# A change to a kernel

A Trainium2 kernel in Tile for eight cores. Each change is traced through the code before it is run; then its result is given, and at the end why.

## The inputs

From the reference program:

~~~python
kernel_name = 'mk_xattn_ffn_d1_seqx_r4_dc12c7'
~~~

The reference program's inputs, by name, type and shape, before any split over the cores:

~~~text
x: bfloat16 [16, 256, 512]
ctx_2048: bfloat16 [16, 256, 512]
L0_xattn_Wq: bfloat16 [512, 2048]
L0_xattn_Wk: bfloat16 [512, 2048]
L0_xattn_Wv: bfloat16 [512, 2048]
L0_xattn_Wo: bfloat16 [2048, 512]
L0_ffn_w_gate: bfloat16 [2048, 512]
L0_ffn_w_up: bfloat16 [2048, 512]
L0_ffn_w_down: bfloat16 [512, 2048]
~~~

## The kernel

This version passes the check below.

~~~python
import concourse.bass as bass
import concourse.tile as tile
from concourse import mybir
AX = ("core_a", "core_b", "hbm")
BF = mybir.dt.bfloat16
F32 = mybir.dt.float32
I32 = mybir.dt.int32
I16 = mybir.dt.int16
ALU = mybir.AluOpType
ACT = mybir.ActivationFunctionType
AXL = mybir.AxisListType
G8 = [list(range(8))]
EPS = 1e-5
def input_shard_spec():
    return {
        "x": (AX, None, None),
        "ctx_2048": (AX, None, None),
        "L0_ffn_w_gate": (AX, None),
        "L0_ffn_w_up": (AX, None),
        "L0_ffn_w_down": (None, AX),
    }
def bc(ap, axis, n):
    a = ap.unsqueeze(axis)
    shp = list(a.shape)
    shp[axis] = n
    return a.broadcast_to(shp)
def kernel(tc, ins, outs):
    nc = tc.nc
    out = outs[0]
    v, s, g, pe = nc.vector, nc.scalar, nc.gpsimd, nc.tensor
    x_d = ins["x"][:, :, :].flatten_outer_dims().rearrange("(t p) d -> p t d", p=128)
    c_d = ins["ctx_2048"][:, :, :].flatten_outer_dims().rearrange("(t p) d -> p t d", p=128)
    wq_d = ins["L0_xattn_Wq"][:, :].rearrange("(c p) n -> p c n", p=128)
    wk_d = ins["L0_xattn_Wk"][:, :].rearrange("(c p) n -> p c n", p=128)
    wv_d = ins["L0_xattn_Wv"][:, :].rearrange("(c p) n -> p c n", p=128)
    wo_d = ins["L0_xattn_Wo"][:, :].rearrange("(c p) n -> p c n", p=128)
    wg_d = ins["L0_ffn_w_gate"][:, :].rearrange("(c p) n -> p c n", p=128)
    wu_d = ins["L0_ffn_w_up"][:, :].rearrange("(c p) n -> p c n", p=128)
    wd_d = ins["L0_ffn_w_down"][:, :].rearrange("(c p) n -> p c n", p=128)
    out_d = out[:, :, :].flatten_outer_dims().rearrange("(r t p) d -> t p r d", r=8, p=128)
    with (
        tc.sbuf_pool(name="const", bufs=1) as K,
        tc.psum_pool(name="ps", bufs=1) as P,
    ):
        A = tc.sbuf_pool(name="attn", bufs=2, reuse_waits="tile")
        W = A.__enter__()
        ident = K.tile([128, 128], BF, name="ident")
        g.memset(ident[:], 0.0)
        g.affine_select(out=ident[:], in_=ident[:], compare_op=ALU.not_equal, fill=1.0, base=0,
                        pattern=[[-1, 128]], channel_multiplier=1)
        eps_pow = K.tile([128, 4], F32, name="negh")
        v.memset(eps_pow[:], -0.5)
        ctx = K.tile([128, 4, 512], BF, name="ctx")
        x = K.tile([128, 4, 512], BF, name="x")
        nc.scalar.dma_start(out=ctx[:], in_=c_d)
        nc.sync.dma_start(out=x[:], in_=x_d)
        wk, wq, wv = ([W.tile([128, 4, 512], BF, name=n, tag=n, bufs=2) for i in range(4)] for n in ("wk", "wq", "wv"))
        wo = K.tile([128, 16, 512], BF, name="wo")
        for i in range(4):
            sl = slice(i * 512, i * 512 + 512)
            nc.sync.dma_start(out=wk[i][:], in_=wk_d[:, :, sl])
            nc.sync.dma_start(out=wq[i][:], in_=wq_d[:, :, sl])
            nc.sync.dma_start(out=wv[i][:], in_=wv_d[:, :, sl])
            if i == 0:
                wraw = {}
                for n, d, shp in (("g", wg_d, [128, 2, 512]), ("u", wu_d, [128, 2, 512]), ("d", wd_d, [128, 4, 256])):
                    wraw[n] = W.tile(shp, BF, name=f"wraw_{n}", bufs=1)
                    nc.sync.dma_start(out=wraw[n][:], in_=d)
        nc.sync.dma_start(out=wo[:], in_=wo_d)
        def transpose_in(src, dst, t):
            tp = P.tile([128, 4, 128], BF, name="tp", tag="tp", bufs=2)
            for c in range(4):
                pe.transpose(tp[:, c, :], src[:, c * 128:(c + 1) * 128], ident[:])
            s.copy(out=dst[:, :, t * 128:(t + 1) * 128], in_=tp[:])
        def layernorm(src, n, mv, rstd):
            for i in range(n):
                st = W.tile([128, 6], F32, name="bnst")
                v.bn_stats(out=st[:], in_=src[i])
                v.bn_aggr(out=mv[:, i, :], in_=st[:])
            ve = W.tile([128, n], F32, name="ve")
            v.tensor_scalar(out=ve[:], in0=mv[:, :, 1], scalar1=EPS, scalar2=None, op0=ALU.add)
            g.tensor_tensor(out=rstd, in0=ve[:], in1=eps_pow[:, 0:n], op=ALU.pow)
        def block_scales(am, nb, tagp):
            e = W.tile([128, nb], F32, name=f"e_{tagp}")
            v.tensor_scalar(out=e[:].bitcast(I32), in0=am.bitcast(I32), scalar1=0x7F800000, scalar2=None,
                            op0=ALU.bitwise_and)
            sc = W.tile([128, nb], F32, name=f"sc_{tagp}")
            v.tensor_scalar(out=sc[:], in0=e[:], scalar1=2.0 ** -125, scalar2=0.25, op0=ALU.max, op1=ALU.mult)
            inv = W.tile([128, nb], F32, name=f"inv_{tagp}")
            v.reciprocal(out=inv[:], in_=sc[:])
            scb = W.tile([128, nb], BF, name=f"scb_{tagp}")
            invb = W.tile([128, nb], BF, name=f"invb_{tagp}")
            v.tensor_copy(out=scb[:], in_=sc[:])
            v.tensor_copy(out=invb[:], in_=inv[:])
            return scb, invb
        def round_mx(y, n, shift, lim, tagp):
            v.tensor_scalar(out=y, in0=y, scalar1=lim, scalar2=-lim, op0=ALU.min, op1=ALU.max)
            a = W.tile([128, n], BF, name=f"a_{tagp}")
            v.tensor_scalar(out=a[:].bitcast(I16), in0=y.bitcast(I16), scalar1=0x7F80, scalar2=None, op0=ALU.bitwise_and)
            v.tensor_scalar(out=a[:], in0=a[:], scalar1=1.0, scalar2=1.5 * 2.0 ** shift, op0=ALU.max, op1=ALU.mult)
            t = W.tile([128, n], F32, name=f"t_{tagp}", bufs=1 if n > 512 else 2)
            g.tensor_tensor(out=t[:], in0=y, in1=a[:], op=ALU.add)
            g.tensor_tensor(out=y, in0=t[:], in1=a[:], op=ALU.subtract)
        cT = K.tile([128, 4, 512], BF, name="cT")
        for t in range(4):
            transpose_in(ctx[:, t, :], cT, t)
        xT = K.tile([128, 4, 512], BF, name="xT")
        mv1 = K.tile([128, 4, 2], F32, name="mv1")
        rs1 = K.tile([128, 4], F32, name="rs1")
        layernorm([x[:, t, :] for t in range(4)], 4, mv1, rs1[:])
        for t in range(4):
            xn = W.tile([128, 512], BF, name="xn")
            v.tensor_scalar(out=xn[:], in0=x[:, t, :], scalar1=mv1[:, t, 0:1], scalar2=rs1[:, t:t + 1],
                            op0=ALU.subtract, op1=ALU.mult)
            transpose_in(xn, xT, t)
        oT = K.tile([128, 16, 512], BF, name="oT")
        def project(i):
            kT = W.tile([128, 4, 512], BF, name="kT")
            qT = W.tile([128, 4, 512], BF, name="qT")
            vv = W.tile([128, 4, 512], BF, name="vv")
            for h in range(4):
                pk = P.tile([128, 512], F32, name="mm", tag="mm", bufs=4)
                for c in range(4):
                    pe.matmul(pk[:], lhsT=wk[i][:, c, h * 128:(h + 1) * 128], rhs=cT[:, c, :], start=c == 0, stop=c == 3)
                s.copy(out=kT[:, h, :], in_=pk[:])
                pq = P.tile([128, 512], F32, name="mm", tag="mm", bufs=4)
                for c in range(4):
                    pe.matmul(pq[:], lhsT=wq[i][:, c, h * 128:(h + 1) * 128], rhs=xT[:, c, :], start=c == 0, stop=c == 3)
                v.tensor_scalar(out=qT[:, h, :], in0=pq[:], scalar1=128.0 ** -0.5, scalar2=None, op0=ALU.mult)
            for t in range(4):
                pv = P.tile([128, 512], F32, name="mm", tag="mm", bufs=4)
                for c in range(4):
                    pe.matmul(pv[:], lhsT=cT[:, c, t * 128:(t + 1) * 128], rhs=wv[i][:, c, :], start=c == 0, stop=c == 3)
                (s.copy if t % 2 else v.tensor_copy)(out=vv[:, t, :], in_=pv[:])
            return kT, qT, vv
        def attend(i, kqv):
            kT, qT, vv = kqv
            for b in range(2):
                for hh in range(2):
                    po = P.tile([128, 2, 256], F32, name="po", tag="po", bufs=1)
                    for h2 in range(2):
                        h = hh * 2 + h2
                        ps = P.tile([128, 2, 256], F32, name="mm", tag="mm", bufs=4)
                        for qt in range(2):
                            pe.matmul(ps[:, qt, :], lhsT=qT[:, h, b * 256 + qt * 128:b * 256 + qt * 128 + 128],
                                      rhs=kT[:, h, b * 256:(b + 1) * 256], start=True, stop=True)
                        nm = W.tile([128, 2], F32, name="nm", bufs=4)
                        v.tensor_reduce(out=nm[:], in_=ps[:], axis=AXL.X, op=ALU.max, negate=True)
                        pp = W.tile([128, 2, 256], BF, name="pp", bufs=3)
                        sm = W.tile([128, 2], F32, name="sm", bufs=4)
                        for qt in range(2):
                            s.activation(out=pp[:, qt, :], in_=ps[:, qt, :], func=ACT.Exp, bias=nm[:, qt:qt + 1],
                                         accum_out=sm[:, qt:qt + 1])
                        rc = W.tile([128, 2], F32, name="rc", bufs=4)
                        v.reciprocal(out=rc[:], in_=sm[:])
                        pt = P.tile([128, 2, 256], BF, name="tp", tag="tp", bufs=2)
                        for qt in range(2):
                            g.tensor_scalar(out=pp[:, qt, :], in0=pp[:, qt, :], scalar1=rc[:, qt:qt + 1], scalar2=1.0,
                                            op0=ALU.mult, op1=ALU.mult)
                            for kt in range(2):
                                pe.transpose(pt[:, kt, qt * 128:(qt + 1) * 128], pp[:, qt, kt * 128:(kt + 1) * 128], ident[:])
                        pts = W.tile([128, 2, 256], BF, name="pts", bufs=3)
                        v.tensor_copy(out=pts[:], in_=pt[:])
                        for kt in range(2):
                            pe.matmul(po[:, h2, :], lhsT=vv[:, b * 2 + kt, h * 128:(h + 1) * 128], rhs=pts[:, kt, :],
                                      start=kt == 0, stop=kt == 1)
                    hg = i * 4 + hh * 2
                    s.copy(out=oT[:, hg:hg + 2, b * 256:(b + 1) * 256], in_=po[:])
        wgall = K.tile([128, 8, 4, 256], BF, name="wgall")
        wuall = K.tile([128, 8, 4, 256], BF, name="wuall")
        wdall = K.tile([128, 8, 2, 512], BF, name="wdall")
        def quant_weight(n):
            raw = wraw[n]
            nr, nf = (2, 512) if n != "d" else (4, 256)
            nb = nf // 32
            am = W.tile([128, nr * nb], F32, name="wam")
            v.tensor_reduce(out=am[:].rearrange("p (r b) -> p r b", r=nr),
                            in_=raw[:].rearrange("p r (b j) -> p r b j", j=32), axis=AXL.X, op=ALU.max,
                            apply_absolute_value=True)
            scb, invb = block_scales(am[:], nr * nb, "w")
            y = W.tile([128, 1024], BF, name="wy", bufs=1)
            y4 = y[:].rearrange("p (r j b) -> p r j b", r=nr, j=32)
            for r in range(nr):
                v.tensor_tensor(out=y4[:, r], in0=raw[:, r, :].rearrange("p (b j) -> p j b", j=32),
                                in1=bc(invb[:, r * nb:(r + 1) * nb], 1, 32), op=ALU.mult)
            round_mx(y[:], 1024, 22, 6.0, "w")
            for r in range(nr):
                v.tensor_tensor(out=y4[:, r], in0=y4[:, r], in1=bc(scb[:, r * nb:(r + 1) * nb], 1, 32), op=ALU.mult)
            yf = y[:].rearrange("p (r f) -> p r f", r=nr)
            if n != "d":
                mine = W.tile([128, 4, 256], BF, name=f"mine_{n}", bufs=1)
                for r in range(2):
                    tp = P.tile([128, 4, 128], BF, name="tp", tag="tp", bufs=2)
                    for c in range(4):
                        pe.transpose(tp[:, c, :], yf[:, r, c * 128:(c + 1) * 128], ident[:])
                    for c in range(4):
                        v.tensor_copy(
                            out=mine[:, c, :].rearrange("p (j b) -> p b j", j=32)[:, r * 4:(r + 1) * 4, :],
                            in_=tp[:, c, :].rearrange("p (b j) -> p b j", j=32))
                dst = wgall if n == "g" else wuall
                pat = "R p c i -> S p R c i"
            else:
                mine = W.tile([128, 2, 512], BF, name="mine_d", bufs=1)
                for e in range(2):
                    tp = P.tile([128, 4, 128], BF, name="tp", tag="tp", bufs=2)
                    for c in range(4):
                        pe.transpose(tp[:, c, :], yf[:, c, e * 128:(e + 1) * 128], ident[:])
                    v.tensor_copy(out=mine[:, e, :], in_=tp[:].rearrange("p c i -> p (c i)"))
                dst = wdall
                pat = "R p e i -> S p R e i"
            with tc.collective(replica_groups=G8, shared_outs=[dst[:]], sems=1) as cc:
                inc = cc.remote_dma_broadcast_einops(dst[:], mine[:], remote_sem=cc.sems[0], repeat=pat)
                cc.wait_inc(cc.sems[0], inc, acquire=[dst[:]])
        kqv = project(0)
        for i in range(4):
            nxt = project(i + 1) if i < 3 else None
            attend(i, kqv)
            kqv = nxt
            if i < 3:
                quant_weight("gud"[i])
        A.__exit__(None, None, None)
        B = tc.sbuf_pool(name="ffn", bufs=2, reuse_waits="tile")
        W = B.__enter__()
        x1 = K.tile([128, 4, 512], F32, name="x1")
        xqT = K.tile([128, 4, 512], BF, name="xqT")
        for t in range(4):
            pw = P.tile([128, 512], F32, name="po", tag="po", bufs=1)
            for h in range(16):
                pe.matmul(pw[:], lhsT=oT[:, h, t * 128:(t + 1) * 128], rhs=wo[:, h, :], start=h == 0, stop=h == 15)
            v.tensor_tensor(out=x1[:, t, :], in0=pw[:], in1=x[:, t, :], op=ALU.add)
            mv = W.tile([128, 1, 2], F32, name="mv2")
            rs = W.tile([128, 1], F32, name="rs2")
            layernorm([x1[:, t, :]], 1, mv, rs[:])
            xn = W.tile([128, 512], BF, name="xn2")
            v.tensor_scalar(out=xn[:].rearrange("p (j b) -> p b j", j=32),
                            in0=x1[:, t, :].rearrange("p (b j) -> p b j", j=32), scalar1=mv[:, 0, 0:1], scalar2=rs[:],
                            op0=ALU.subtract, op1=ALU.mult)
            am = W.tile([128, 16], F32, name="xam")
            v.tensor_reduce(out=am[:], in_=xn[:].rearrange("p (j b) -> p b j", j=32), axis=AXL.X, op=ALU.max,
                            apply_absolute_value=True)
            scb, invb = block_scales(am[:], 16, "x")
            xv = xn[:].rearrange("p (j b) -> p j b", j=32)
            v.tensor_tensor(out=xv, in0=xv, in1=bc(invb[:], 1, 32), op=ALU.mult)
            round_mx(xn[:], 512, 20, 7.5, "x")
            v.tensor_tensor(out=xv, in0=xv, in1=bc(scb[:], 1, 32), op=ALU.mult)
            transpose_in(xn, xqT, t)
        for t in range(4):
            pd = P.tile([128, 512], F32, name="pd", tag="pd", bufs=1)
            for q in range(4):
                pg = P.tile([128, 512], F32, name="mm", tag="mm", bufs=4)
                pu = P.tile([128, 512], F32, name="mm", tag="mm", bufs=4)
                for w, p_ in ((wgall, pg), (wuall, pu)):
                    for c in range(4):
                        pe.matmul(p_[:], lhsT=xqT[:, c, t * 128:(t + 1) * 128], rhs=w[:, 2 * q:2 * q + 2, c, :],
                                  start=c == 0, stop=c == 3)
                sg = W.tile([128, 512], F32, name="sg")
                s.activation(out=sg[:], in_=pg[:], func=ACT.Silu)
                y = W.tile([128, 512], BF, name="iy", bufs=3)
                v.tensor_tensor(out=y[:], in0=pu[:], in1=sg[:], op=ALU.mult)
                am = W.tile([128, 16], F32, name="iam")
                v.tensor_reduce(out=am[:].rearrange("p (s b) -> p s b", s=2),
                                in_=y[:].rearrange("p (s j b) -> p s b j", s=2, j=32), axis=AXL.X, op=ALU.max,
                                apply_absolute_value=True)
                scb, invb = block_scales(am[:], 16, "i")
                y4 = y[:].rearrange("p (s j b) -> p s j b", s=2, j=32)
                v.tensor_tensor(out=y4, in0=y4, in1=bc(invb[:].rearrange("p (s b) -> p s b", s=2), 2, 32), op=ALU.mult)
                round_mx(y[:], 512, 20, 7.5, "i")
                v.tensor_tensor(out=y4, in0=y4, in1=bc(scb[:].rearrange("p (s b) -> p s b", s=2), 2, 32), op=ALU.mult)
                tp = P.tile([128, 4, 128], BF, name="tp", tag="tp", bufs=2)
                for c in range(4):
                    pe.transpose(tp[:, c, :], y[:, c * 128:(c + 1) * 128], ident[:])
                iT = W.tile([128, 4, 128], BF, name="iT", bufs=3)
                s.copy(out=iT[:], in_=tp[:])
                for c in range(4):
                    pe.matmul(pd[:], lhsT=iT[:, c, :], rhs=wdall[:, 2 * q + c // 2, c % 2, :],
                              start=q == 0 and c == 0, stop=q == 3 and c == 3)
            om = W.tile([128, 512], BF, name="om")
            v.tensor_tensor(out=om[:], in0=pd[:], in1=x1[:, t, :], op=ALU.add)
            ev = W.tile([128, 8, 512], BF, name="ev")
            with tc.collective(replica_groups=G8, shared_outs=[ev[:]], sems=1) as cc:
                inc = cc.remote_dma_broadcast_einops(ev[:], om[:], remote_sem=cc.sems[0], repeat="R p d -> S p R d")
                cc.wait_inc(cc.sems[0], inc, acquire=[ev[:]])
            nc.sync.dma_start(out=out_d[t], in_=ev[:])
        B.__exit__(None, None, None)
~~~

## The check

Each version is built for the chip and then run in the instruction-level simulator with its race detector on. The run must end, and the outputs must be finite and agree with the reference within bounds. A version can fail by a data race, a semaphore race, a deadlock, NaN or inf, wrong values, a read of memory that it has not written, or a refusal by the build. The simulator fills memory that was never written with NaN and refuses most reads of bytes that still belong to an earlier tile. Tile gives a tile its slot at its first write; tiles of one tag take their slots in the order in which the code first writes them, while other ready work may be reordered; a deadlock over slots is found when the kernel is built. The race detector takes semaphore waits and drains, with what follows from them, as order. Queue order serves between TensorE's matmuls and transposes, except in the row-tile case below; on another engine it does not order a compute instruction's write after an earlier compute instruction's read, whatever the distance. It also counts as data races, when nothing orders them, two engines on one PSUM bank and 32-partition quadrant, reads included; two matmuls from different row tiles of one tiling mode into one bank and quadrant; and two Pool instructions in which different Q7 cores both read or both write the same 16 partitions, the cores being counted from each operand's start partition. A wait on an engine's compute instruction covers its earlier compute instructions. Most reads of SBUF or PSUM bytes last written under another tensor's name are refused, padding included.

## Change 1, to the kernel above

~~~diff
--- before.py
+++ after.py
@@ -40,8 +40,10 @@
     out_d = out[:, :, :].flatten_outer_dims().rearrange("(r t p) d -> t p r d", r=8, p=128)
     with (
         tc.sbuf_pool(name="const", bufs=1) as K,
-        tc.psum_pool(name="ps", bufs=1) as P,
+        tc.manual_schedule(engines={mybir.EngineType.PE}),
     ):
+        PA = tc.psum_pool(name="psa", bufs=1)
+        P = PA.__enter__()
         A = tc.sbuf_pool(name="attn", bufs=2, reuse_waits="tile")
         W = A.__enter__()
         ident = K.tile([128, 128], BF, name="ident")
@@ -81,17 +83,13 @@
             v.tensor_scalar(out=ve[:], in0=mv[:, :, 1], scalar1=EPS, scalar2=None, op0=ALU.add)
             g.tensor_tensor(out=rstd, in0=ve[:], in1=eps_pow[:, 0:n], op=ALU.pow)
         def block_scales(am, nb, tagp):
-            e = W.tile([128, nb], F32, name=f"e_{tagp}")
-            v.tensor_scalar(out=e[:].bitcast(I32), in0=am.bitcast(I32), scalar1=0x7F800000, scalar2=None,
-                            op0=ALU.bitwise_and)
-            sc = W.tile([128, nb], F32, name=f"sc_{tagp}")
-            v.tensor_scalar(out=sc[:], in0=e[:], scalar1=2.0 ** -125, scalar2=0.25, op0=ALU.max, op1=ALU.mult)
-            inv = W.tile([128, nb], F32, name=f"inv_{tagp}")
-            v.reciprocal(out=inv[:], in_=sc[:])
+            e = W.tile([128, nb], I16, name=f"e_{tagp}")
+            v.tensor_scalar(out=e[:], in0=am.bitcast(I16), scalar1=0x7F80, scalar2=None, op0=ALU.bitwise_and)
             scb = W.tile([128, nb], BF, name=f"scb_{tagp}")
+            v.tensor_scalar(out=scb[:].bitcast(I16), in0=e[:], scalar1=256, scalar2=256, op0=ALU.max, op1=ALU.subtract)
             invb = W.tile([128, nb], BF, name=f"invb_{tagp}")
-            v.tensor_copy(out=scb[:], in_=sc[:])
-            v.tensor_copy(out=invb[:], in_=inv[:])
+            v.tensor_scalar(out=invb[:].bitcast(I16), in0=scb[:].bitcast(I16), scalar1=-1, scalar2=32512,
+                            op0=ALU.mult, op1=ALU.add)
             return scb, invb
         def round_mx(y, n, shift, lim, tagp):
             v.tensor_scalar(out=y, in0=y, scalar1=lim, scalar2=-lim, op0=ALU.min, op1=ALU.max)
@@ -108,64 +106,74 @@
         mv1 = K.tile([128, 4, 2], F32, name="mv1")
         rs1 = K.tile([128, 4], F32, name="rs1")
         layernorm([x[:, t, :] for t in range(4)], 4, mv1, rs1[:])
+        xns = []
         for t in range(4):
-            xn = W.tile([128, 512], BF, name="xn")
+            xn = W.tile([128, 512], BF, name="xn", bufs=4)
             v.tensor_scalar(out=xn[:], in0=x[:, t, :], scalar1=mv1[:, t, 0:1], scalar2=rs1[:, t:t + 1],
                             op0=ALU.subtract, op1=ALU.mult)
-            transpose_in(xn, xT, t)
+            xns.append(xn)
         oT = K.tile([128, 16, 512], BF, name="oT")
-        def project(i):
+        def proj_items(i):
             kT = W.tile([128, 4, 512], BF, name="kT")
             qT = W.tile([128, 4, 512], BF, name="qT")
             vv = W.tile([128, 4, 512], BF, name="vv")
-            for h in range(4):
-                pk = P.tile([128, 512], F32, name="mm", tag="mm", bufs=4)
-                for c in range(4):
-                    pe.matmul(pk[:], lhsT=wk[i][:, c, h * 128:(h + 1) * 128], rhs=cT[:, c, :], start=c == 0, stop=c == 3)
-                s.copy(out=kT[:, h, :], in_=pk[:])
-                pq = P.tile([128, 512], F32, name="mm", tag="mm", bufs=4)
-                for c in range(4):
-                    pe.matmul(pq[:], lhsT=wq[i][:, c, h * 128:(h + 1) * 128], rhs=xT[:, c, :], start=c == 0, stop=c == 3)
-                v.tensor_scalar(out=qT[:, h, :], in0=pq[:], scalar1=128.0 ** -0.5, scalar2=None, op0=ALU.mult)
-            for t in range(4):
-                pv = P.tile([128, 512], F32, name="mm", tag="mm", bufs=4)
-                for c in range(4):
-                    pe.matmul(pv[:], lhsT=cT[:, c, t * 128:(t + 1) * 128], rhs=wv[i][:, c, :], start=c == 0, stop=c == 3)
-                (s.copy if t % 2 else v.tensor_copy)(out=vv[:, t, :], in_=pv[:])
-            return kT, qT, vv
-        def attend(i, kqv):
-            kT, qT, vv = kqv
-            for b in range(2):
-                for hh in range(2):
-                    po = P.tile([128, 2, 256], F32, name="po", tag="po", bufs=1)
-                    for h2 in range(2):
-                        h = hh * 2 + h2
-                        ps = P.tile([128, 2, 256], F32, name="mm", tag="mm", bufs=4)
-                        for qt in range(2):
-                            pe.matmul(ps[:, qt, :], lhsT=qT[:, h, b * 256 + qt * 128:b * 256 + qt * 128 + 128],
-                                      rhs=kT[:, h, b * 256:(b + 1) * 256], start=True, stop=True)
-                        nm = W.tile([128, 2], F32, name="nm", bufs=4)
-                        v.tensor_reduce(out=nm[:], in_=ps[:], axis=AXL.X, op=ALU.max, negate=True)
-                        pp = W.tile([128, 2, 256], BF, name="pp", bufs=3)
-                        sm = W.tile([128, 2], F32, name="sm", bufs=4)
-                        for qt in range(2):
-                            s.activation(out=pp[:, qt, :], in_=ps[:, qt, :], func=ACT.Exp, bias=nm[:, qt:qt + 1],
-                                         accum_out=sm[:, qt:qt + 1])
-                        rc = W.tile([128, 2], F32, name="rc", bufs=4)
-                        v.reciprocal(out=rc[:], in_=sm[:])
-                        pt = P.tile([128, 2, 256], BF, name="tp", tag="tp", bufs=2)
-                        for qt in range(2):
-                            g.tensor_scalar(out=pp[:, qt, :], in0=pp[:, qt, :], scalar1=rc[:, qt:qt + 1], scalar2=1.0,
-                                            op0=ALU.mult, op1=ALU.mult)
-                            for kt in range(2):
-                                pe.transpose(pt[:, kt, qt * 128:(qt + 1) * 128], pp[:, qt, kt * 128:(kt + 1) * 128], ident[:])
-                        pts = W.tile([128, 2, 256], BF, name="pts", bufs=3)
-                        v.tensor_copy(out=pts[:], in_=pt[:])
-                        for kt in range(2):
-                            pe.matmul(po[:, h2, :], lhsT=vv[:, b * 2 + kt, h * 128:(h + 1) * 128], rhs=pts[:, kt, :],
-                                      start=kt == 0, stop=kt == 1)
-                    hg = i * 4 + hh * 2
-                    s.copy(out=oT[:, hg:hg + 2, b * 256:(b + 1) * 256], in_=po[:])
+            def kq(w, src, dst, h, sc):
+                def f():
+                    p_ = P.tile([128, 512], F32, name="mm", tag="mm", bufs=2)
+                    for c in range(4):
+                        pe.matmul(p_[:], lhsT=w[:, c, h * 128:(h + 1) * 128], rhs=src[:, c, :], start=c == 0, stop=c == 3)
+                    s.mul(out=dst[:, h, :], in_=p_[:], mul=sc)
+                return f
+            def vf(t):
+                def f():
+                    p_ = P.tile([128, 512], F32, name="mm", tag="mm", bufs=2)
+                    for c in range(4):
+                        pe.matmul(p_[:], lhsT=cT[:, c, t * 128:(t + 1) * 128], rhs=wv[i][:, c, :], start=c == 0, stop=c == 3)
+                    s.copy(out=vv[:, t, :], in_=p_[:])
+                return f
+            k = [kq(wk[i], cT, kT, h, 1.0) for h in range(4)]
+            q = [kq(wq[i], xT, qT, h, 128.0 ** -0.5) for h in range(4)]
+            w = [vf(t) for t in range(4)]
+            return (kT, qT, vv), k, q, w
+        class Unit:
+            pass
+        def stage_s(u):
+            kT, qT, vv = kqv[u.i]
+            ps = P.tile([128, 2, 256], F32, name="s", tag="s", bufs=3)
+            for qt in range(2):
+                pe.matmul(ps[:, qt, :], lhsT=qT[:, u.h, u.b * 256 + qt * 128:u.b * 256 + qt * 128 + 128],
+                          rhs=kT[:, u.h, u.b * 256:(u.b + 1) * 256], start=True, stop=True)
+            nm = W.tile([128, 2], F32, name="nm", bufs=4)
+            v.tensor_reduce(out=nm[:], in_=ps[:], axis=AXL.X, op=ALU.max, negate=True)
+            u.pp = W.tile([128, 2, 256], BF, name="pp", bufs=4)
+            sm = W.tile([128, 2], F32, name="sm", bufs=4)
+            for qt in range(2):
+                s.activation(out=u.pp[:, qt, :], in_=ps[:, qt, :], func=ACT.Exp, bias=nm[:, qt:qt + 1],
+                             accum_out=sm[:, qt:qt + 1])
+            rc = W.tile([128, 2], F32, name="rc", bufs=4)
+            v.reciprocal(out=rc[:], in_=sm[:])
+            for qt in range(2):
+                g.tensor_scalar(out=u.pp[:, qt, :], in0=u.pp[:, qt, :], scalar1=rc[:, qt:qt + 1], scalar2=1.0,
+                                op0=ALU.mult, op1=ALU.mult)
+        def stage_t(u):
+            pt = P.tile([128, 2, 256], BF, name="tp", tag="tp", bufs=2)
+            for qt in range(2):
+                for kt in range(2):
+                    pe.transpose(pt[:, kt, qt * 128:(qt + 1) * 128], u.pp[:, qt, kt * 128:(kt + 1) * 128], ident[:])
+            u.pts = W.tile([128, 2, 256], BF, name="pts", bufs=3)
+            v.tensor_copy(out=u.pts[:], in_=pt[:])
+        po_cur = [None]
+        def stage_v(u):
+            vv = kqv[u.i][2]
+            if u.h % 2 == 0:
+                po_cur[0] = P.tile([128, 2, 256], F32, name="po", tag="po", bufs=1)
+            po = po_cur[0]
+            for kt in range(2):
+                pe.matmul(po[:, u.h % 2, :], lhsT=vv[:, u.b * 2 + kt, u.h * 128:(u.h + 1) * 128], rhs=u.pts[:, kt, :],
+                          start=kt == 0, stop=kt == 1)
+            if u.h % 2:
+                hg = u.i * 4 + u.h - 1
+                s.copy(out=oT[:, hg:hg + 2, u.b * 256:(u.b + 1) * 256], in_=po[:])
         wgall = K.tile([128, 8, 4, 256], BF, name="wgall")
         wuall = K.tile([128, 8, 4, 256], BF, name="wuall")
         wdall = K.tile([128, 8, 2, 512], BF, name="wdall")
@@ -173,12 +181,12 @@
             raw = wraw[n]
             nr, nf = (2, 512) if n != "d" else (4, 256)
             nb = nf // 32
-            am = W.tile([128, nr * nb], F32, name="wam")
+            am = W.tile([128, nr * nb], BF, name="wam")
             v.tensor_reduce(out=am[:].rearrange("p (r b) -> p r b", r=nr),
                             in_=raw[:].rearrange("p r (b j) -> p r b j", j=32), axis=AXL.X, op=ALU.max,
                             apply_absolute_value=True)
             scb, invb = block_scales(am[:], nr * nb, "w")
-            y = W.tile([128, 1024], BF, name="wy", bufs=1)
+            y = W.tile([128, 1024], BF, name="wy", bufs=3)
             y4 = y[:].rearrange("p (r j b) -> p r j b", r=nr, j=32)
             for r in range(nr):
                 v.tensor_tensor(out=y4[:, r], in0=raw[:, r, :].rearrange("p (b j) -> p j b", j=32),
@@ -189,7 +197,7 @@
             yf = y[:].rearrange("p (r f) -> p r f", r=nr)
             if n != "d":
                 mine = W.tile([128, 4, 256], BF, name=f"mine_{n}", bufs=1)
-                for r in range(2):
+                def tr(r):
                     tp = P.tile([128, 4, 128], BF, name="tp", tag="tp", bufs=2)
                     for c in range(4):
                         pe.transpose(tp[:, c, :], yf[:, r, c * 128:(c + 1) * 128], ident[:])
@@ -201,41 +209,36 @@
                 pat = "R p c i -> S p R c i"
             else:
                 mine = W.tile([128, 2, 512], BF, name="mine_d", bufs=1)
-                for e in range(2):
+                def tr(e):
                     tp = P.tile([128, 4, 128], BF, name="tp", tag="tp", bufs=2)
                     for c in range(4):
                         pe.transpose(tp[:, c, :], yf[:, c, e * 128:(e + 1) * 128], ident[:])
                     v.tensor_copy(out=mine[:, e, :], in_=tp[:].rearrange("p c i -> p (c i)"))
                 dst = wdall
                 pat = "R p e i -> S p R e i"
-            with tc.collective(replica_groups=G8, shared_outs=[dst[:]], sems=1) as cc:
-                inc = cc.remote_dma_broadcast_einops(dst[:], mine[:], remote_sem=cc.sems[0], repeat=pat)
-                cc.wait_inc(cc.sems[0], inc, acquire=[dst[:]])
-        kqv = project(0)
-        for i in range(4):
-            nxt = project(i + 1) if i < 3 else None
-            attend(i, kqv)
-            kqv = nxt
-            if i < 3:
-                quant_weight("gud"[i])
-        A.__exit__(None, None, None)
-        B = tc.sbuf_pool(name="ffn", bufs=2, reuse_waits="tile")
-        W = B.__enter__()
+            def send():
+                with tc.collective(replica_groups=G8, shared_outs=[dst[:]], sems=1) as cc:
+                    inc = cc.remote_dma_broadcast_einops(dst[:], mine[:], remote_sem=cc.sems[0], repeat=pat)
+                    cc.wait_inc(cc.sems[0], inc, acquire=[dst[:]])
+            return [lambda: tr(0), lambda: (tr(1), send())]
         x1 = K.tile([128, 4, 512], F32, name="x1")
         xqT = K.tile([128, 4, 512], BF, name="xqT")
-        for t in range(4):
-            pw = P.tile([128, 512], F32, name="po", tag="po", bufs=1)
-            for h in range(16):
-                pe.matmul(pw[:], lhsT=oT[:, h, t * 128:(t + 1) * 128], rhs=wo[:, h, :], start=h == 0, stop=h == 15)
-            v.tensor_tensor(out=x1[:, t, :], in0=pw[:], in1=x[:, t, :], op=ALU.add)
+        pws = {}
+        def wo_part(t, hs):
+            if t not in pws:
+                pws[t] = P.tile([128, 512], F32, name="mm", tag="mm", bufs=2)
+            for h in hs:
+                pe.matmul(pws[t][:], lhsT=oT[:, h, t * 128:(t + 1) * 128], rhs=wo[:, h, :], start=h == 0, stop=h == 15)
+        def ln2(t):
+            v.tensor_tensor(out=x1[:, t, :], in0=pws[t][:], in1=x[:, t, :], op=ALU.add)
             mv = W.tile([128, 1, 2], F32, name="mv2")
             rs = W.tile([128, 1], F32, name="rs2")
             layernorm([x1[:, t, :]], 1, mv, rs[:])
-            xn = W.tile([128, 512], BF, name="xn2")
+            xn = K.tile([128, 512], BF, name="xn2", bufs=4)
             v.tensor_scalar(out=xn[:].rearrange("p (j b) -> p b j", j=32),
                             in0=x1[:, t, :].rearrange("p (b j) -> p b j", j=32), scalar1=mv[:, 0, 0:1], scalar2=rs[:],
                             op0=ALU.subtract, op1=ALU.mult)
-            am = W.tile([128, 16], F32, name="xam")
+            am = W.tile([128, 16], BF, name="xam")
             v.tensor_reduce(out=am[:], in_=xn[:].rearrange("p (j b) -> p b j", j=32), axis=AXL.X, op=ALU.max,
                             apply_absolute_value=True)
             scb, invb = block_scales(am[:], 16, "x")
@@ -243,42 +246,123 @@
             v.tensor_tensor(out=xv, in0=xv, in1=bc(invb[:], 1, 32), op=ALU.mult)
             round_mx(xn[:], 512, 20, 7.5, "x")
             v.tensor_tensor(out=xv, in0=xv, in1=bc(scb[:], 1, 32), op=ALU.mult)
-            transpose_in(xn, xqT, t)
+            return xn
+        kqv = {}
+        kqv[0], k, q, w = proj_items(0)
+        k[0](), k[1]()
         for t in range(4):
-            pd = P.tile([128, 512], F32, name="pd", tag="pd", bufs=1)
-            for q in range(4):
-                pg = P.tile([128, 512], F32, name="mm", tag="mm", bufs=4)
-                pu = P.tile([128, 512], F32, name="mm", tag="mm", bufs=4)
-                for w, p_ in ((wgall, pg), (wuall, pu)):
-                    for c in range(4):
-                        pe.matmul(p_[:], lhsT=xqT[:, c, t * 128:(t + 1) * 128], rhs=w[:, 2 * q:2 * q + 2, c, :],
-                                  start=c == 0, stop=c == 3)
-                sg = W.tile([128, 512], F32, name="sg")
-                s.activation(out=sg[:], in_=pg[:], func=ACT.Silu)
-                y = W.tile([128, 512], BF, name="iy", bufs=3)
-                v.tensor_tensor(out=y[:], in0=pu[:], in1=sg[:], op=ALU.mult)
-                am = W.tile([128, 16], F32, name="iam")
-                v.tensor_reduce(out=am[:].rearrange("p (s b) -> p s b", s=2),
-                                in_=y[:].rearrange("p (s j b) -> p s b j", s=2, j=32), axis=AXL.X, op=ALU.max,
-                                apply_absolute_value=True)
-                scb, invb = block_scales(am[:], 16, "i")
-                y4 = y[:].rearrange("p (s j b) -> p s j b", s=2, j=32)
-                v.tensor_tensor(out=y4, in0=y4, in1=bc(invb[:].rearrange("p (s b) -> p s b", s=2), 2, 32), op=ALU.mult)
-                round_mx(y[:], 512, 20, 7.5, "i")
-                v.tensor_tensor(out=y4, in0=y4, in1=bc(scb[:].rearrange("p (s b) -> p s b", s=2), 2, 32), op=ALU.mult)
-                tp = P.tile([128, 4, 128], BF, name="tp", tag="tp", bufs=2)
+            transpose_in(xns[t], xT, t)
+        q[0](), q[1](), w[0](), w[1]()
+        units = []
+        for i in range(4):
+            for b in range(2):
+                for h in range(4):
+                    u = Unit()
+                    u.i, u.b, u.h = i, b, h
+                    units.append(u)
+        fill = [k[2], q[2], k[3], q[3], w[2], w[3]]
+        stage_s(units[0]), stage_s(units[1])
+        wprep = {}
+        for n, u in enumerate(units):
+            if n % 8 == 0 and u.i < 3:
+                kqv[u.i + 1], k, q, w = proj_items(u.i + 1)
+                fill += [k[0], q[0], k[1], q[1], w[0], w[1], k[2], q[2], k[3], q[3], w[2], w[3]]
+                wprep["gud"[u.i]] = quant_weight("gud"[u.i])
+            if n == 24:
+                fill += [lambda hs=hs, t=t: wo_part(t, hs) for hs in (range(0, 4), range(4, 8), range(8, 12)) for t in (0, 1)]
+            if n + 2 < 32:
+                stage_s(units[n + 2])
+            left = 8 - n % 8
+            take = -(-len(fill) // left)
+            for _ in range(take // 2 + take % 2):
+                fill.pop(0)()
+            stage_t(u)
+            for _ in range(take // 2):
+                fill.pop(0)()
+            if n in (10, 11):
+                wprep["g"].pop(0)()
+            if n in (15, 16):
+                wprep["u"].pop(0)()
+            if n in (21, 22):
+                wprep["d"].pop(0)()
+            stage_v(u)
+            if n == 29:
+                wo_part(0, range(12, 16)), wo_part(1, range(12, 16))
+        xn2 = {}
+        xn2[0] = ln2(0)
+        xn2[1] = ln2(1)
+        wo_part(2, range(16))
+        xn2[2] = ln2(2)
+        wo_part(3, range(16))
+        xn2[3] = ln2(3)
+        transpose_in(xn2[0], xqT, 0)
+        transpose_in(xn2[1], xqT, 1)
+        A.__exit__(None, None, None)
+        PA.__exit__(None, None, None)
+        PB = tc.psum_pool(name="psb", bufs=1, reuse_waits="tile")
+        P = PB.__enter__()
+        B = tc.sbuf_pool(name="ffn", bufs=2, reuse_waits="tile")
+        W = B.__enter__()
+        ys = {}
+        its = {}
+        pds = {}
+        def ffn_g(n):
+            t, q = divmod(n, 4)
+            pg = P.tile([128, 512], F32, name="gu", tag="gu", bufs=4)
+            pu = P.tile([128, 512], F32, name="gu", tag="gu", bufs=4)
+            for w, p_ in ((wgall, pg), (wuall, pu)):
                 for c in range(4):
-                    pe.transpose(tp[:, c, :], y[:, c * 128:(c + 1) * 128], ident[:])
-                iT = W.tile([128, 4, 128], BF, name="iT", bufs=3)
-                s.copy(out=iT[:], in_=tp[:])
-                for c in range(4):
-                    pe.matmul(pd[:], lhsT=iT[:, c, :], rhs=wdall[:, 2 * q + c // 2, c % 2, :],
-                              start=q == 0 and c == 0, stop=q == 3 and c == 3)
-            om = W.tile([128, 512], BF, name="om")
-            v.tensor_tensor(out=om[:], in0=pd[:], in1=x1[:, t, :], op=ALU.add)
-            ev = W.tile([128, 8, 512], BF, name="ev")
-            with tc.collective(replica_groups=G8, shared_outs=[ev[:]], sems=1) as cc:
-                inc = cc.remote_dma_broadcast_einops(ev[:], om[:], remote_sem=cc.sems[0], repeat="R p d -> S p R d")
-                cc.wait_inc(cc.sems[0], inc, acquire=[ev[:]])
-            nc.sync.dma_start(out=out_d[t], in_=ev[:])
+                    pe.matmul(p_[:], lhsT=xqT[:, c, t * 128:(t + 1) * 128], rhs=w[:, 2 * q:2 * q + 2, c, :],
+                              start=c == 0, stop=c == 3)
+            sg = W.tile([128, 512], F32, name="sg", bufs=3)
+            s.activation(out=sg[:], in_=pg[:], func=ACT.Silu)
+            y = W.tile([128, 512], BF, name="iy", bufs=5)
+            v.tensor_tensor(out=y[:], in0=pu[:], in1=sg[:], op=ALU.mult)
+            am = W.tile([128, 16], BF, name="iam", bufs=4)
+            v.tensor_reduce(out=am[:].rearrange("p (s b) -> p s b", s=2),
+                            in_=y[:].rearrange("p (s j b) -> p s b j", s=2, j=32), axis=AXL.X, op=ALU.max,
+                            apply_absolute_value=True)
+            scb, invb = block_scales(am[:], 16, "i")
+            y4 = y[:].rearrange("p (s j b) -> p s j b", s=2, j=32)
+            v.tensor_tensor(out=y4, in0=y4, in1=bc(invb[:].rearrange("p (s b) -> p s b", s=2), 2, 32), op=ALU.mult)
+            round_mx(y[:], 512, 20, 7.5, "i")
+            v.tensor_tensor(out=y4, in0=y4, in1=bc(scb[:].rearrange("p (s b) -> p s b", s=2), 2, 32), op=ALU.mult)
+            ys[n] = y
+        def ffn_t(n):
+            tp = P.tile([128, 4, 128], BF, name="tp", tag="tp", bufs=2)
+            for c in range(4):
+                pe.transpose(tp[:, c, :], ys[n][:, c * 128:(c + 1) * 128], ident[:])
+            its[n] = W.tile([128, 4, 128], BF, name="iT", bufs=3)
+            s.copy(out=its[n][:], in_=tp[:])
+        def ffn_d(n):
+            t, q = divmod(n, 4)
+            if q == 0:
+                pds[t] = P.tile([128, 512], F32, name="pd", tag="pd", bufs=2)
+            for c in range(4):
+                pe.matmul(pds[t][:], lhsT=its[n][:, c, :], rhs=wdall[:, 2 * q + c // 2, c % 2, :],
+                          start=q == 0 and c == 0, stop=q == 3 and c == 3)
+            if q == 3:
+                nsp = 2 if t == 3 else 1
+                wd = 512 // nsp
+                for e in range(nsp):
+                    sl = slice(e * wd, e * wd + wd)
+                    om = W.tile([128, wd], BF, name="om", tag="om", bufs=3)
+                    v.tensor_tensor(out=om[:], in0=pds[t][:, sl], in1=x1[:, t, sl], op=ALU.add)
+                    ev = W.tile([128, 8, wd], BF, name="ev", tag="ev", bufs=3)
+                    with tc.collective(replica_groups=G8, shared_outs=[ev[:]], sems=1) as cc:
+                        inc = cc.remote_dma_broadcast_einops(ev[:], om[:], remote_sem=cc.sems[0], repeat="R p d -> S p R d")
+                        cc.wait_inc(cc.sems[0], inc, acquire=[ev[:]])
+                    nc.sync.dma_start(out=out_d[t][:, :, sl], in_=ev[:])
+        ffn_g(0), ffn_g(1)
+        transpose_in(xn2[2], xqT, 2)
+        ffn_g(2)
+        transpose_in(xn2[3], xqT, 3)
+        for n in range(17):
+            if n + 3 < 16:
+                ffn_g(n + 3)
+            if n < 16:
+                ffn_t(n)
+            if n >= 1:
+                ffn_d(n - 1)
         B.__exit__(None, None, None)
+        PB.__exit__(None, None, None)
~~~

### Trace

1. The diff, hunk by hunk.
   - The PSUM pool becomes an explicit `PA`, and PE goes under `tc.manual_schedule`.
   - `block_scales` moves to I16 arithmetic on a BF16 `am`; the tags `sc_*` and `inv_*` go.
   - `xn` gets bufs=4, with its transposes moved later. `project` becomes `proj_items`, whose closures write `kT`, `qT`, `vv` through tag `mm` (2). `attend` becomes `stage_s` (tag `s`, 3), `stage_t` (`tp`, 2) and `stage_v` (`po`, 1).
   - `quant_weight`: `wam` BF16, `wy` bufs=3, transposes and send returned as lambdas.
   - `wo_part` uses `mm`; `ln2` writes `xn2` in pool K, bufs=4.
   - A new driver loop has a `fill` list. A second PSUM pool `PB` has `gu` 4, `tp` 2, `pd` 2; the FFN is pipelined and the last output is split in two.

2. PSUM banks. In `PA`, `mm` 2 + `s` 3 + `tp` 2 + `po` 1 = 8. In `PB`, `gu` 4 + `tp` 2 + `pd` 2 = 8. Each tile is at most 512 fp32, one 2 KiB bank. The Trainium skill's PSUM page gives 8 banks per partition, so both phases fit exactly.

3. Does the I16 `block_scales` give the same scales? Before, sc = max(e, 2^-125) * 0.25. In BF16 bits 2^-125 is exponent 2, that is 2 * 128 = 256, and a factor 0.25 subtracts 2 * 128 = 256. `scalar1=256, scalar2=256, op0=ALU.max, op1=ALU.subtract` matches, except that the floor becomes 0 where it was 2^-127. The reciprocal of exponent E is 254 - E, and 254 * 128 = 32512, which is `scalar1=-1, scalar2=32512`. The integers stay below 2^24, where the Trainium skill's Vector engine page calls the fp32 arithmetic exact. `am` is a maximum of absolute values of BF16 inputs, so a BF16 output loses nothing. The values hold.

4. Who writes the operands of each `stage_s`? It reads `qT[:, u.h, ...]` and `kT[:, u.h, ...]`. The writers are `s.mul(out=dst[:, h, :], in_=p_[:], mul=sc)` inside the closures `k[h]` and `q[h]`; no other line writes these tiles. Calling `proj_items(0)` only builds closures and issues nothing. The order of calls before the loop is:
   - `k[0](), k[1]()`, then four `transpose_in(xns[t], xT, t)`;
   - `q[0](), q[1](), w[0](), w[1]()`;
   - `fill = [k[2], q[2], k[3], q[3], w[2], w[3]]`, not called;
   - `stage_s(units[0]), stage_s(units[1])`, which use i=0, b=0, h=0 and h=1.

   Heads 0 and 1 of both tiles are written, so these two reads are covered.

5. First trip, n=0. `proj_items(1)` rebinds k, q, w and adds 12 items, so `fill` holds 18, the old `k[2]` first. `quant_weight("g")` runs on other engines. Next comes `if n + 2 < 32: stage_s(units[n + 2])`, that is `units[2]`: i=0, b=0, h=2. Only afterwards are `left = 8`, `take = ceil(18/8) = 3` computed and items popped: two before `stage_t`, one after it.

   Could `k[2]` have run by then? Its sole reference is the head of `fill`, whose first `pop(0)` is below this `stage_s`. So the score matmul reads `kT[:, 2, 0:256]` and `qT[:, 2, 0:128]`, then `qT[:, 2, 128:256]`, before any line writes head 2.

6. Can scheduling repair that order? Dependencies follow the traced order: the matmul precedes the `s.mul` into `kT[:, 2, :]`, so the later write becomes a write after a read and must wait for the matmul. PE is also in manual order, so the matmuls of `k[2]` stay behind the score matmul. No schedule puts the data there first. The `kT` and `qT` tiles already own slots through heads 0 and 1, and this is their first use, so the head-2 bytes hold nothing written under these tiles.

7. Second trip, n=1. Three items have been popped: `k[2]`, `q[2]`, `k[3]`. `stage_s(units[3])` has h=3; `kT[:, 3, :]` is now written, but `q[3]` is next in `fill`. `qT[:, 3, ...]` is a second unwritten read.

8. Middle trips. Does the same happen at a block boundary? Takes in the first block run 3, 3, 2, 2, 2, 2, so 14 are popped before n=6. These are the 6 old items plus `k0 q0 k1 q1 w0 w1 k2 q2` of block 1. `units[8]` (h=0) at n=6 and `units[9]` (h=1) at n=7 are covered, and the list empties at n=7, before `units[10]`. In block 1 the takes 2, 2, 2, 2, 1, 1 leave 2 of 12 before n=14, so `units[16]` is covered. The fault is confined to the start.

9. Last trips and `wo_part`. At n=24 the list is empty; six lambdas then hold both `mm` slots for t=0 and 1, with heads 0 to 11 finished by n=23. At n=29 heads 12 to 15 for t=0, 1 read columns 0 to 255, which are b=0, written through `stage_v` of n=25 and n=27. `ln2(0)` frees a slot before `wo_part(2, ...)` takes one. This order closes with no cycle.

10. FFN. `ffn_g(0)` and `ffn_g(1)` use q=0, 1 of t=0, with `xqT` for t=0 transposed earlier. t=2 is transposed before `ffn_g(8)`. `its` has 3 slots and is consumed one trip later. At n=16 only `ffn_d(15)` runs, and its split writes slices 0:256 and 256:512. The indices stay within range.

11. Weighing. The reads in steps 5 and 7 are certain on every schedule and come first in the attention phase; no possible fault elsewhere was found ahead of them. The first expected failure is a matmul reading never-written SBUF in `kT` and `qT` head 2. The simulator's NaN fill could make the same fault surface as NaN, but the cause is the unwritten read.

Verdict before the run: it reads memory that it has not written, or goes out of bounds (chance of passing: 4 in 100).

### Result

The version read memory that it had not written, or went out of bounds.

~~~text
concourse.bass_interp.WorkerFailure: Worker process crashed during simulation: 1 (exit code 1), 2 (exit code 1), 3 (exit code 1), 4 (exit code 1), 5 (exit code 1), 6 (exit code 1), 7 (exit code 1), 8 (exit code 1)
Worker 1 raised RuntimeError: Attempt to read data for sbuf tensor qT_206 (id: 46) accessed memory that's uninitialized
(The other workers' errors are in this exception's `raised`, and on stderr.)
~~~

## Trying a fix

Steps 5 and 7 already found this: the message's uninitialized `qT_206` is block 0's `qT`, whose head 2 is read at n=0 before `q[2]` runs; step 7 gives `q[3]`. A repair must issue `k[2]` and `q[2]` before the loop and both head-3 items before n=1.

~~~diff
--- before.py
+++ after.py
@@ -261,5 +261,6 @@
                     u.i, u.b, u.h = i, b, h
                     units.append(u)
-        fill = [k[2], q[2], k[3], q[3], w[2], w[3]]
+        k[2](), q[2]()
+        fill = [k[3], q[3], w[2], w[3]]
         stage_s(units[0]), stage_s(units[1])
         wprep = {}
~~~

At n=0 `fill` now holds 16 items and every take in the first block is 2. Thus `k[3]` and `q[3]` run at n=0, before `units[3]`, and `w[2]`, `w[3]` at n=1, before batch 1 at n=4. Block 1's heads 0 and 1 finish by n=3, ahead of n=6. No tile or slot is added. The remaining risk is a fault further on, in the pool change, the collectives or the FFN, that the crash hid. Chance of passing: 82 in 100.

The patched version passed the check.

The run confirms that the early calls cure the unwritten reads and that nothing later fails the check; the patched version was not run on a chip. `k[2]` and `q[2]` give up their place among the `fill` items of n=0. The "must issue `k[2]` and `q[2]` before the loop" written before the run is too strict: ahead of `stage_s(units[2])` within n=0 is early enough. In the same way the head-3 items need only come ahead of `stage_s(units[3])` within n=1.

## Why change 1 failed

The rule comes from the check's text: bytes must be written before they are read. Tile keeps the traced order of dependent accesses, so a write traced after the read cannot supply its data. Before the change, `project(0)` wrote all four heads of both tiles before `attend(0, kqv)` was called.

By the code a chip would be harmed: the scores for heads 2 and 3 of batch 0 in the first block would use stale SBUF contents (not run).

The trace in hindsight. Steps 5 to 7 decided it, and they hold. Recounted for the failing version: the takes of 3, 3, 2, 2, 2, 2 give 14, block 1 leaves 2 items before n=14, and PSUM totals 8 banks in each phase.

Step 11 left open whether the fault would surface as NaN; the message settles it as a refused uninitialized read. The patched version leaves both head-3 items queued and still covers them at n=1, because the takes at n=0 pop both. It keeps the I16 scales of step 3 and the pipelined parts of steps 9 and 10, and it passed with them.

To carry over. When inline producer calls become a queue of closures drained inside a software-pipelined loop, run the first trips and the block boundaries by hand, and check that each lookahead consumer comes after the call, popped or direct, that writes its slice.
